# A change to a kernel

A Trainium2 kernel in raw Bass for eight cores. Each change is traced through the code before it is run; then its result is given, and at the end why.

## The inputs

The reference program's inputs, by name, type and shape, before any split over the cores:

~~~text
x: float32 [8, 112, 1024]
ctx_4096: float32 [8, 375, 1024]
L0_attn_W_in: float32 [4096, 1024]
L0_attn_conv_w: float32 [2048, 4]
L0_attn_conv_b: float32 [2048]
L0_attn_W_x: float32 [96, 2048]
L0_attn_W_dt: float32 [2048, 64]
L0_attn_b_dt: float32 [2048]
L0_attn_A_log: float32 [2048, 16]
L0_attn_D: float32 [2048]
L0_attn_W_out: float32 [1024, 2048]
L0_ffn_router_weight: float32 [64, 1024]
L0_ffn_router_bias: float32 [64]
L0_ffn_expert_bias: float32 [64, 1024]
~~~

## The kernel

This version passes the check below. Parts that the changes do not touch are left out, as marked.

~~~python
import concourse.bass as bass
from concourse import mybir
from contextlib import ExitStack
F32 = mybir.dt.float32
ALU = mybir.AluOpType
ACT = mybir.ActivationFunctionType
AX = mybir.AxisListType
NCORES = 8
L, H = 112, 1024
DI, NS, R, KC = 2048, 16, 64, 4
SK, E = 375, 64
P = 128
NI, NK = DI // P, H // P
HALF = H // 2
SSM = R + 2 * NS
SC = SK // 3
LN_EPS, RMS_EPS = 1e-5, 1e-6
LOG_EXP = "natural_log_exp_and_others"
GT = 4
NG = NI // GT
ST = 2
NU = 4
SUBS = NI // ST
UPS = NS // NU
UNITS = SUBS * UPS
# ... lines 26 to 56 stand in the diff
def decoder_layer(nc, x, ctx, ctx_t, w_in, w_out, w_x, w_dt, consts, means, w_router, b_router, e_bias, out):
    bc_rows = nc.dram_tensor("bc_rows", (2, NS * L), F32, kind="Internal").ap()
# ... lines 59 to 66 stand in the diff
        xn = sb("xn", [L, H])
        xnT = sb("xnT", [P, NK, L])
        xs = sb("xs", [P, NI, L])
        xd = sb("xd", [P, NI, L])
        wr = sb("wr", [P, SLOTS, NK * P])
        wx = sb("wx", [P, NI, SSM])
        wdt = sb("wdt", [R + 1, DI])
        cst = sb("cst", [P, NCONST])
        a_neg = sb("a_neg", [P, NI, NS])
        mean_w = sb("mean_w", [SSM, SSM])
        ident = sb("ident", [P, P])
        ssm = sb("ssm", [SSM, L])
        ssm_sq = sb("ssm_sq", [SSM, L])
        ssm_rs = sb("ssm_rs", [SSM, 2, L])
        ts = sb("ts", [R + 1, L])
        bc = sb("bc", [SSM, L])
        bc_all = sb("bc_all", [P, 2, NS, L])
# ... lines 84 to 95 stand in the diff
        rb = sb("rb", [P, E])
        eb = sb("eb", [E, H])
        ones = sb("ones", [P, 1])
        kmean = sb("kmean", [SC, 3])
        kmean_all = sb("kmean_all", [P, SK])
        logit = sb("logit", [L, E])
        eps = sb("eps", [P, 2])
        stats = sb("stats", [L, 3, 28])
        e_s = sb("e_s", [L, SK])
        eT = sb("eT", [SC, 3, L])
        sm = sb("sm", [L, 16])
        e_r = sb("e_r", [L, E])
        rest = sb("rest", [L, E])
        w_r = sb("w_r", [L, E])
        rT = sb("rT", [E, L])
        res = sb("res", [L, H])
        def const(name):
            at, n = CONST[name]
            return cst[:, at:at + n]
# ... lines 115 to 132 stand in the diff
        kT_in, kv_in, rw_in, eb_in = sem("kT_in"), sem("kv_in"), sem("rw_in"), sem("eb_in")
        w_used = sem("w_used")
        setup = sem("setup")
        ones_ready = sem("ones_ready")
        decay_zero = sem("decay_zero")
        stat = sem("stat")
        mv_ready, lv_ready, rs_ready, xn_ready = sem("mv_ready"), sem("lv_ready"), sem("rs_ready"), sem("xn_ready")
        xT_full = sem("xT_full")
# ... lines 141 to 153 stand in the diff
        out_done = sem("out_done")
        x1_ready, s_full, max_ready, e_ready, rec_ready = (sem(n) for n in ("x1_ready", "s_full", "max_ready", "e_ready", "rec_ready"))
        eT_full, eT_ready, pv_full, x2_ready = (sem(n) for n in ("eT_full", "eT_ready", "pv_full", "x2_ready"))
        l_full, rmax_ready, er_ready, top = (sem(n) for n in ("l_full", "rmax_ready", "er_ready", "top"))
        wr_ready, wT_full, wT_ready, wsum_ready = (sem(n) for n in ("wr_ready", "wT_full", "wT_ready", "wsum_ready"))
        kmean_ready, kmean_full, kmean_copied = sem("kmean_ready"), sem("kmean_full"), sem("kmean_copied")
        kT_centred, wsum_full, rw_centred = sem("kT_centred"), sem("wsum_full"), sem("rw_centred")
        last_hc, l_ready, esum_ready = sem("last_hc"), sem("l_ready"), sem("esum_ready")
# ... lines 162 to 169 stand in the diff
            return t[:, k * HALF:(k + 1) * HALF]
        def quarter(t, k):
            return t[:, k * QUARTER:(k + 1) * QUARTER]
        block = stack.enter_context(nc.Block())
        @block.sync
        def _(sp):
            def load_tile(n):
                kind, t = USES[n]
                src = {"x": w_in[t], "gate": w_in[(NI + t) % (2 * NI)], "out": w_out[t % NI]}[kind]
                if n >= SLOTS:
# ... lines 180 to 206 stand in the diff
            sp.dma_start(quarter(out, 3), quarter(res, 3)).then_inc(stored, 16)
            sp.wait_ge(stored, 48)
        @block.gpsimd
        def _(pool):
            pool.memset(ident[:, :], 0.0).then_inc(setup, 1)
            pool.memset(eps[:, 0:1], LN_EPS)
            pool.memset(eps[:, 1:2], RMS_EPS).then_inc(setup, 1)
# ... lines 214 to 220 stand in the diff
                d = dsk[:, tiles].unsqueeze(2).to_broadcast([P, GT, L])
                pool.tensor_tensor(xd[:, tiles, :], xs[:, tiles, :], d, ALU.mult).then_inc(xd_ready, 1)
            pool.wait_ge(const_in, 16)
            for g in range(NG):
                skip(g)
            pool.wait_ge(xd_ready, NG)
            for q in range(UNITS - 1):
                n0 = NU * (q % UPS)
                if q == 0:
                    pool.wait_ge(bc_copied, 2)
                elif q < UPS:
                    pool.wait_ge(bc_in[q - 1], 16)
                pool.wait_ge(scan_done, q + 1)
# ... lines 234 to 243 stand in the diff
                pool.tensor_tensor(kT[:, k, :], kT[:, k, :], kmean_all[:, :], ALU.add).then_inc(kT_centred, 1)
        @block.scalar
        def _(act):
            def norm_scale(k):
                act.wait_ge(mv_ready, k + 1)
                act.activation(stats[:, k, LOGV:LOGV + 1], stats[:, k, VAR:VAR + 1], ACT.Ln, bias=eps[0:L, 0:1]).then_inc(lv_ready, 1)
                act.wait_ge(lv_ready, k + 1)
                act.activation(stats[:, k, RSTD:RSTD + 1], stats[:, k, LOGV:LOGV + 1], ACT.Exp, scale=-0.5).then_inc(rs_ready, 1)
            def norm_columns(k):
                for p, (a, b) in enumerate(PIECES[k]):
# ... lines 254 to 265 left out
            def silu(i):
                act.wait_ge(conv_step, (KC - 1) * (i + 1))
                act.activation(xs[:, i, :], xs[:, i, :], ACT.Silu).then_inc(x_silu, 1)
            for i in range(NI):
                act.wait_ge(w_used, USE[("x", i)] + 1)
                act.activation(xs[:, i, :], XB[i % 4][:, 0:L], ACT.Identity, bias=cb[:, i:i + 1],
                               scale=cw[:, i, KC - 1:KC]).then_inc(conv_started, 1)
                if i:
                    silu(i - 1)
# ... lines 275 to 283 stand in the diff
            def soft_exp(p):
                act.wait_ge(z_abs, p + 1)
                act.activation(soft[:, 1, 0:dt_columns(p)], soft[:, 0, 0:dt_columns(p)], ACT.Exp, scale=-1.0).then_inc(z_exp, 1)
            def soft_log(p):
                act.wait_ge(z_exp, p + 1)
# ... lines 289 to 294 stand in the diff
            def gate_log(g):
                act.wait_ge(g_exp, g + 1)
                act.activation(gate[:, 1, :], gate[:, 0, :], ACT.Ln, bias=1.0).then_inc(g_log, 1)
            def gate_sigmoid(g):
                act.wait_ge(g_log, g + 1)
                if g:
                    act.wait_ge(sg_ready, g)
# ... lines 302 to 320 stand in the diff
            def y_rows(s):
# ... lines 322 to 358 stand in the diff
                if c:
                    act.wait_ge(kmean_ready, c)
# ... lines 361 to 380 stand in the diff
            act.dma_start(quarter(out, 2), quarter(res, 2)).then_inc(stored, 16)
        @block.tensor
        def _(pe):
            def turn(o, i, start=True, stop=True):
                k = i.shape[0]
                return pe.matmul(o, lhsT=i, rhs=ident[0:k, 0:k], start=start, stop=stop, is_transpose=True)
            def rows_turn(k, src, ready, p):
                pe.wait_ge(ready, p + 1)
                a, b = PIECES[k][p]
                for j in range(a, b):
                    last = turn(XNT[k][p][:, (j - a) * L:(j - a + 1) * L], src[:, j * P:(j + 1) * P])
# ... lines 392 to 396 left out
            def project(what, o, ks=range(NK)):
                w = weights(what) if ks[0] == 0 else wr[:, USE[what] % SLOTS, :]
                for k in ks:
                    last = pe.matmul(o, lhsT=w[:, k * P:(k + 1) * P], rhs=xnT[:, k, :], start=(k == 0), stop=(k == NK - 1))
                if ks[-1] == NK - 1:
                    last.then_inc(w_used, 1)
            def x_tile(i, ks=range(NK)):
                if i >= 4 and ks[0] == 0:
                    pe.wait_ge(conv_step, (KC - 1) * (i - 3))
# ... lines 406 to 472 stand in the diff
                if t < NI - ST and k == 1:
                    last.then_inc(w_used, 1)
            def router_sums():
                pe.wait_ge(rw_in, 32)
                for k in range(NK):
                    last = pe.matmul(OUT[1][:, 0:E], lhsT=ones[:, :].to_broadcast([P, P]), rhs=rw[:, k, :],
# ... lines 479 to 495 stand in the diff
                pe.wait_ge(xT_ready, p + 1)
                x_tile(0, range(a, b))
            for i in range(1, NI):
# ... lines 499 to 505 left out
            gate_tile(0, range(0, 5))
            for i in range(NI - 3, NI):
                ssm_tile(i)
            gate_tile(0, range(5, 8))
# ... lines 510 to 547 stand in the diff
            rows_turn(1, rows, x1_ready, 0)
            out_tile(NI - 1, [1])
            for p, (a, b) in enumerate(PIECES[1]):
# ... lines 551 to 557 stand in the diff
            router_sums()
            for c in range(3):
                pe.wait_ge(e_ready, min(c, 1) + 1)
                turn(ET[c][0:SC, 0:L], e_s[:, c * SC:(c + 1) * SC]).then_inc(eT_full, 1)
            for p, (at, n) in enumerate(((0, HALF), (HALF, QUARTER), (HALF + QUARTER, QUARTER))):
                for c in range(3):
# ... lines 564 to 566 left out
                    last = pe.matmul(PV[p][0:L, 0:n], lhsT=eT[:, c, :], rhs=kv[:, c, at:at + n],
                                     start=(c == 0), stop=(c == 2))
                last.then_inc(pv_full, 1)
            pe.wait_ge(rw_centred, 1)
            rows_turn(2, rows, x2_ready, 1)
            for p, (a, b) in enumerate(PIECES[2]):
                pe.wait_ge(xT_ready, BEFORE[2] + p + 1)
# ... lines 574 to 584 stand in the diff
                pe.matmul(MIX[p][0:L, 0:QUARTER], lhsT=rT[:, :], rhs=quarter(eb, p),
                          start=True, stop=True).then_inc(mix_full, 1)
        @block.vector
        def _(dve):
            def moments(k, p, columns):
                dve.bn_stats(stats[:, k, 6 * p:6 * p + 6], columns).then_inc(stat, 1)
            def norm_stats(k, pieces, total):
                dve.wait_ge(stat, total)
                dve.bn_aggr(stats[:, k, MEAN:VAR + 1], stats[:, k, 0:6 * pieces]).then_inc(mv_ready, 1)
# ... lines 594 to 600 left out
            for p in range(4):
                dve.tensor_scalar(quarter(xn, p), quarter(rows, p), stats[:, 0, MEAN:MEAN + 1], stats[:, 0, RSTD:RSTD + 1],
                                  ALU.subtract, ALU.mult).then_inc(xn_ready, 1)
            dve.wait_ge(a_exp, 1)
            dve.tensor_scalar(a_neg[:, :, :], a_neg[:, :, :], -1.0, None, ALU.mult).then_inc(a_ready, 1)
            dve.wait_ge(const_in, 16)
            for i in range(NI):
                dve.wait_ge(conv_started, i + 1)
                for back in range(1, KC):
                    if back > 1:
                        dve.wait_ge(conv_step, (KC - 1) * i + back - 1)
# ... lines 612 to 650 stand in the diff
                    dve.wait_ge(bc_in[q - 1], 16)
                if q >= DRIVES:
# ... lines 653 to 659 stand in the diff
                dve.wait_ge(decay_ready, q + 1)
                dve.wait_ge(drive_done, q + 1)
# ... lines 662 to 677 stand in the diff
                if q == UNITS - 1:
                    dve.wait_ge(scan_done, UNITS)
# ... lines 680 to 693 stand in the diff
                dve.tensor_tensor(half(rows, part), half(rows, part), OUT[part][0:L, :], ALU.add).then_inc(x1_ready, 1)
                dve.wait_ge(x1_ready, part + 1)
# ... lines 696 to 702 stand in the diff
            for c in range(3):
                dve.wait_ge(eT_full, c + 1)
                dve.tensor_copy(eT[:, c, :], ET[c][0:SC, 0:L]).then_inc(eT_ready, 1)
            dve.wait_ge(e_ready, 2)
            dve.tensor_tensor(sm[:, 1:2], sm[:, 10:11], sm[:, 11:12], ALU.add).then_inc(esum_ready, 1)
            dve.wait_ge(esum_ready, 1)
            dve.reciprocal(sm[:, 2:3], sm[:, 1:2]).then_inc(rec_ready, 1)
            dve.wait_ge(wsum_full, 1)
            dve.scalar_tensor_tensor(rw[:, :, :], OUT[1][:, 0:E].unsqueeze(1).to_broadcast([P, NK, E]), -1.0 / H, rw[:, :, :],
                                     ALU.mult, ALU.add).then_inc(rw_centred, 1)
            dve.wait_ge(rec_ready, 1)
            for p, (at, n) in enumerate(((0, HALF), (HALF, QUARTER), (HALF + QUARTER, QUARTER))):
                dve.wait_ge(pv_full, p + 1)
                dve.scalar_tensor_tensor(rows[:, at:at + n], PV[p][0:L, 0:n], sm[:, 2:3],
                                         rows[:, at:at + n], ALU.mult, ALU.add).then_inc(x2_ready, 1)
                dve.wait_ge(x2_ready, p + 1)
                for m in range(at // QUARTER, (at + n) // QUARTER):
                    moments(2, m, quarter(rows, m))
# ... lines 721 to 727 stand in the diff
            dve.wait_ge(top, 2)
            dve.tensor_scalar(sm[:, 3:4], sm[:, 8:9], -1.0, None, ALU.mult).then_inc(rmax_ready, 1)
            dve.match_replace(rest[:, :], sm[:, 8:16], logit[:, :], TAKEN).then_inc(top, 1)
            dve.wait_ge(top, 3)
            dve.wait_ge(er_ready, 1)
            dve.scalar_tensor_tensor(w_r[:, :], rest[:, :], TAKEN, e_r[:, :], ALU.is_equal, ALU.mult).then_inc(wr_ready, 1)
            dve.reciprocal(sm[:, 5:6], sm[:, 4:5]).then_inc(top, 1)
            dve.wait_ge(wr_ready, 1)
            dve.reduce_sum(sm[:, 7:8], w_r[:, :], AX.X).then_inc(wsum_ready, 1)
# ... lines 737 to 749 left out
def kernel(**inputs):
# ... lines 751 to 770 left out
    ctx_t = a["ctx_4096"].reshape(NCORES, SK, NK, P).transpose(0, 3, 2, 1)
# ... lines 772 to 775 left out
    args = [nc.dram_tensor(k, in_maps[0][k].shape, F32, kind="ExternalInput").ap() for k in order]
    args.append(nc.dram_tensor("out", (L, H), F32, kind="ExternalOutput").ap())
# ... lines 778 to 780 left out
~~~

## The check

Each version is built for the chip and then run in the instruction-level simulator with its race detector on. The run must end, and the outputs must be finite and agree with the reference within bounds. A version can fail by a data race, a semaphore race, a deadlock, NaN or inf, wrong values, a read of memory that it has not written, or a refusal by the build. The simulator fills memory that was never written with NaN and refuses most reads of bytes that still belong to an earlier tile.

## Change 1, to the kernel above

~~~diff
--- before.py
+++ after.py
@@ -26,31 +26,30 @@
 UPG = UNITS // NG
 W = GT * L
 LAG = 2
-DECAYS, DRIVES, STATES = 3, 3, 4
+DECAYS, DRIVES, STATES = 2, 3, 4
 SLOTS = 11
-GATE_AT = list(range(2 * GT)) + [11, 15, 19, 20]
-OUT_AT = [UPS * s + 8 + i for s in range(SUBS - 2) for i in range(ST)]
-JOBS = {}
-for _t, _u in enumerate(GATE_AT):
-    JOBS.setdefault(_u, []).append(("gate", GT + _t))
-for _t, _u in enumerate(OUT_AT):
-    JOBS.setdefault(_u, []).append(("out", _t))
-JOBS[UNITS] = [("out", t) for t in range(NI - 2 * ST, NI)]
-USES = [("x", t) for t in range(NI)] + [("gate", t) for t in range(GT)] + [j for u in sorted(JOBS) for j in JOBS[u]]
+USES = [("x", t) for t in range(NI)] + [("gate", t) for t in range(NI)] + [("out", t) for t in range(NI)]
 USE = {what: n for n, what in enumerate(USES)}
-AHEAD = NI + 2 * GT
+CONTEXT_AT = 2 * NI
 SSM_FROM = 6
 PIECES = [[(0, 2), (2, 4), (4, 6), (6, 8)], [(0, 4), (4, 8)], [(0, 4), (4, 6), (6, 8)]]
 BEFORE = [sum(len(p) for p in PIECES[:k]) for k in range(len(PIECES))]
 QUARTER = H // 4
 MEAN, VAR, LOGV, RSTD = range(24, 28)
-XD_POOL = [1, 2, 3, 4]
 TAKEN = -3.4028234663852886e38
 WARM = 5
-GATE_ACT = {1: 0, 5: 1, 9: 2, 21: 3}
-GATE_DVE = {3: 0, 7: 1, 11: 2, 23: 3}
-DT_PE, DT_ACT, DT_DVE = 2, 3, 5
-DT_PARTS = [(0, ST), (ST, GT)] + [(GT * g, GT * (g + 1)) for g in range(1, NG)]
+DT_PARTS = [(0, 2), (2, 4), (4, 8), (12, 16), (8, 12)]
+EARLY = 3
+GATE_TILES = {2: [4], 3: [5], 4: [6], 5: [7], 7: [8], 8: [9], 9: [10, 11], 11: [12], 12: [13], 13: [14], 14: [15]}
+DT_PE = {0: 1, 4: 2, 8: 3, 12: 4}
+OUT_TILES = {17 + t: t for t in range(NI - 2)}
+SOFT_ACT = {0: 1, 4: 2, 8: 3, 12: 4}
+LOG_ACT = {0: 1, 5: 2, 9: 3, 13: 4}
+COPY_ACT = {2: 1, 6: 2, 10: 3, 14: 4}
+STEP_DVE = {1: 1, 6: 2, 10: 3, 14: 4}
+DRIVE_DVE = {1: 1, 7: 2, 10: 3, 15: 4}
+GATE_ACT = {2: 0, 6: 1, 10: 2, 15: 3}
+GATE_DVE = {3: 0, 8: 1, 11: 2, 16: 3}
 CONST = {"conv_w": (0, NI * KC), "conv_b": (NI * KC, NI), "a_log": (NI * (KC + 1), NI * NS),
          "d_skip": (NI * (KC + 1 + NS), NI)}
 NCONST = NI * (KC + 2 + NS)
@@ -59,8 +58,8 @@
     with ExitStack() as stack:
         def sb(name, shape):
             return stack.enter_context(nc.sbuf_tensor(name, shape, F32))
-        def bank(name):
-            return stack.enter_context(nc.psum_tensor(name, [P, 512], F32))
+        def bank(name, banks=1):
+            return stack.enter_context(nc.psum_tensor(name, [P, 512 * banks], F32))
         def sem(name):
             return stack.enter_context(nc.semaphore(name))
         rows = sb("rows", [L, H])
@@ -84,12 +83,12 @@
         soft = sb("soft", [P, 3, W])
         gate = sb("gate", [P, 3, W])
         sg = sb("sg", [P, NI, L])
-        u = sb("u", [P, 2, GT, L])
-        decay = sb("decay", [P, DECAYS, NU, ST, L])
+        dt = sb("dt", [P, NI, L])
+        u_last = sb("u_last", [P, W])
         drv = sb("drv", [P, DRIVES, NU, ST, L])
         h = sb("h", [P, STATES, NU, ST, L])
         y_t = sb("y_t", [L, 2, ST * P])
-        v = sb("v", [P, 2, ST, L])
+        v = sb("v", [P, NI, L])
         kT = sb("kT", [P, NK, SK])
         kv = sb("kv", [SC, 3, H])
         rw = sb("rw", [P, NK, E])
@@ -115,18 +114,22 @@
         cw = const("conv_w").rearrange("p (i k) -> p i k", i=NI)
         cb = const("conv_b")
         dsk = const("d_skip")
-        Z = [bank("z0"), bank("z1")]
-        GB = bank("gate_bank")
-        Y = [bank("y0"), bank("y1")]
-        YT = bank("y_turned")
-        OUT = [bank("out0"), bank("out1")]
-        XB = [GB, OUT[1], YT, Y[1]]
-        XNT = [(Z[0], Z[1], OUT[0], Y[0]), (GB, YT), (GB, YT, Y[0])]
-        ET = (Z[0], GB, YT)
-        PV = (Y[0], Y[1], OUT[0])
-        MIX = (OUT[0], OUT[1], GB, YT)
-        DT_BANK = (Z[0], YT, Z[1], Z[0], Z[1])
-        GATE_BANK = [OUT[0], OUT[1], GB, GB]
+        D = [bank("decay0", 2), bank("decay1", 2)]
+        U, YB = bank("u"), bank("y")
+        M = [bank("shared0"), bank("shared1")]
+        DA, DB = [d[:, 0:512] for d in D], [d[:, 512:1024] for d in D]
+        decay = [d[:, 0:NU * ST * L].rearrange("p (n i t) -> p n i t", n=NU, i=ST) for d in D]
+        u = U[:, 0:W].rearrange("p (j t) -> p j t", j=GT)
+        Y, YT = YB[0:L, 0:ST * P], YB[:, ST * P:ST * (P + L)]
+        OUT = M
+        XB = [DA[0], DB[0], DA[1], DB[1]]
+        XNT = [(M[0], M[1], U, YB), (DA[1], DB[1]), (DA[1], DB[1], YB)]
+        KMEAN, SCORE, TURNED = DA[0], DB[0], DA[0]
+        ET = (DA[0], DA[1], DB[1])
+        PV = (YB, U, M[0])
+        MIX = (M[0], M[1], DA[1], DB[1])
+        DT_BANK = (M[0], M[0], M[1], M[0], M[1])
+        GATE_BANK = (M[1], M[0], M[1], M[0])
         x_in = [sem("x_in0"), sem("x_in1")]
         const_in, wx_in, wdt_in, mean_in = sem("const_in"), sem("wx_in"), sem("wdt_in"), sem("mean_in")
         w_in_sem = [sem(f"w_in{s}") for s in range(SLOTS)]
@@ -141,13 +144,13 @@
         xT_ready = sem("xT_ready")
         a_exp, a_ready = sem("a_exp"), sem("a_ready")
         conv_started, conv_step, x_silu = sem("conv_started"), sem("conv_step"), sem("x_silu")
-        xd_ready, xd_added = sem("xd_ready"), sem("xd_added")
+        xd_ready = sem("xd_ready")
         ssm_full, ssm_copied, sq_ready, mean_full = sem("ssm_full"), sem("ssm_copied"), sem("sq_ready"), sem("mean_full")
         ms_log, ms_rs, ts_ready, bc_ready = sem("ms_log"), sem("ms_rs"), sem("ts_ready"), sem("bc_ready")
         bc_full, bc_copied, bc_stored = sem("bc_full"), sem("bc_copied"), sem("bc_stored")
         bc_in = [sem(f"bc_in{c}") for c in range(1, UPS)]
         z_full, z_abs, z_exp, z_log = sem("z_full"), sem("z_abs"), sem("z_exp"), sem("z_log")
-        dt_ready, u_ready = sem("dt_ready"), sem("u_ready")
+        dt_ready, dt_copied, u_ready, u_moved = sem("dt_ready"), sem("dt_copied"), sem("u_ready"), sem("u_moved")
         g_exp, g_log, g_sig, sg_ready = sem("g_exp"), sem("g_log"), sem("g_sig"), sem("sg_ready")
         decay_ready, drive_done, scan_done, hc_done = sem("decay_ready"), sem("drive_done"), sem("scan_done"), sem("hc_done")
         summed, y_out, y_turned, v_ready = sem("summed"), sem("y_out"), sem("y_turned"), sem("v_ready")
@@ -162,8 +165,9 @@
         mix_full, res_ready, stored = (sem(n) for n in ("mix_full", "res_ready", "stored"))
         x3_ready = [sem("x3_ready0"), sem("x3_ready1")]
         def dt_part(tile):
-            part = [first <= tile < end for first, end in DT_PARTS].index(True)
-            return part, (tile - DT_PARTS[part][0]) * L
+            return [first <= tile < end for first, end in DT_PARTS].index(True)
+        def part_tiles(part):
+            return slice(*DT_PARTS[part])
         def dt_columns(part):
             return (DT_PARTS[part][1] - DT_PARTS[part][0]) * L
         def half(t, k):
@@ -180,27 +184,18 @@
                     sp.wait_ge(w_used, n - SLOTS + 1)
                 sp.dma_start(wr[:, n % SLOTS, :], src).then_inc(w_in_sem[n % SLOTS], 16)
             sp.dma_start(half(rows, 0), half(x, 0)).then_inc(x_in[0], 16)
-            def broadcast():
-                sp.wait_ge(bc_ready, 1)
-                sp.dma_start(bc_rows.rearrange("s (n t) -> (s n) t", n=NS), bc[R:SSM, :]).then_inc(bc_stored, 16)
-                sp.wait_ge(bc_stored, 16)
-                for c in range(1, UPS):
-                    part = bc_rows[:, c * NU * L:(c + 1) * NU * L]
-                    sp.dma_start(bc_all[:, :, c * NU:(c + 1) * NU, :].rearrange("p s n t -> p s (n t)"),
-                                 part.partition_broadcast(P)).then_inc(bc_in[c - 1], 16)
             for n in range(len(USES)):
-                if n == AHEAD:
-                    broadcast()
                 load_tile(n)
                 if n == SSM_FROM:
                     sp.dma_start(wx[:, :, :], w_x).then_inc(wx_in, 16)
                 if n == 11:
                     sp.dma_start(wdt[:, :], w_dt).then_inc(wdt_in, 16)
-            sp.dma_start(kv[:, :, :], ctx.rearrange("(c p) n -> p c n", p=SC)).then_inc(kv_in, 16)
-            sp.dma_start(kT[:, :, :], ctx_t).then_inc(kT_in, 16)
-            sp.dma_start(rw[:, :, :], w_router).then_inc(rw_in, 16)
-            sp.dma_start(rb[:, :], b_router[0, :].partition_broadcast(P)).then_inc(rw_in, 16)
-            sp.dma_start(eb[:, :], e_bias).then_inc(eb_in, 16)
+                if n == CONTEXT_AT:
+                    sp.dma_start(kv[:, :, :], ctx.rearrange("(c p) n -> p c n", p=SC)).then_inc(kv_in, 16)
+                    sp.dma_start(kT[:, :, :], ctx_t).then_inc(kT_in, 16)
+                    sp.dma_start(rw[:, :, :], w_router).then_inc(rw_in, 16)
+                    sp.dma_start(rb[:, :], b_router[0, :].partition_broadcast(P)).then_inc(rw_in, 16)
+                    sp.dma_start(eb[:, :], e_bias).then_inc(eb_in, 16)
             sp.wait_ge(res_ready, 2)
             sp.dma_start(half(out, 0), half(res, 0)).then_inc(stored, 16)
             sp.wait_ge(res_ready, 4)
@@ -214,7 +209,6 @@
             pool.wait_ge(setup, 2)
             pool.affine_select(out=ident[:, :], in_=ident[:, :], compare_op=ALU.not_equal, fill=1.0, base=0,
                                pattern=[[-1, P]], channel_multiplier=1).then_inc(setup, 1)
-            pool.memset(decay[:, :, :, :, 0:1].rearrange("p s n i t -> p (s n i) t"), 0.0).then_inc(decay_zero, 1)
             def skip(g):
                 pool.wait_ge(x_silu, GT * (g + 1))
                 tiles = slice(GT * g, GT * (g + 1))
@@ -234,10 +228,6 @@
                 c_n = bc_all[:, 1, n0:n0 + NU, :].unsqueeze(2).to_broadcast([P, NU, ST, L])
                 hc = h[:, q % STATES, :, :, :]
                 pool.tensor_tensor(hc, hc, c_n, ALU.mult).then_inc(hc_done, 1)
-                if q % UPS == 0 and q // UPS in XD_POOL:
-                    pool.wait_ge(hc_done, q + 1)
-                    first = h[:, q % STATES, 0, :, :]
-                    pool.tensor_tensor(first, first, xd[:, ST * (q // UPS):ST * (q // UPS + 1), :], ALU.add).then_inc(xd_added, 1)
             pool.wait_ge(kT_in, 16)
             pool.wait_ge(kmean_copied, 1)
             for k in range(NK):
@@ -275,9 +265,11 @@
             silu(NI - 1)
             act.preload_act_table_set(LOG_EXP)
             act.wait_ge(mean_full, 1)
-            act.activation(ssm_rs[:, 0, :], YT[0:SSM, 0:L], ACT.Ln, bias=eps[0:SSM, 1:2]).then_inc(ms_log, 1)
+            act.activation(ssm_rs[:, 0, :], M[0][0:SSM, 0:L], ACT.Ln, bias=eps[0:SSM, 1:2]).then_inc(ms_log, 1)
             act.wait_ge(ms_log, 1)
             act.activation(ssm_rs[:, 1, :], ssm_rs[:, 0, :], ACT.Exp, scale=-0.5).then_inc(ms_rs, 1)
+            act.wait_ge(bc_ready, 1)
+            act.dma_start(bc_rows.rearrange("s (n t) -> (s n) t", n=NS), bc[R:SSM, :]).then_inc(bc_stored, 16)
             def soft_abs(p):
                 act.wait_ge(z_full, p + 1)
                 act.activation(soft[:, 0, 0:dt_columns(p)], DT_BANK[p][:, 0:dt_columns(p)], ACT.Abs).then_inc(z_abs, 1)
@@ -289,6 +281,10 @@
                 if p:
                     act.wait_ge(dt_ready, p)
                 act.activation(soft[:, 2, 0:dt_columns(p)], soft[:, 1, 0:dt_columns(p)], ACT.Ln, bias=1.0).then_inc(z_log, 1)
+            def dt_copy(p):
+                act.wait_ge(dt_ready, p + 1)
+                act.copy(dt[:, part_tiles(p), :].rearrange("p i t -> p (i t)"),
+                         DT_BANK[p][:, 0:dt_columns(p)]).then_inc(dt_copied, 1)
             def gate_exp(g):
                 act.wait_ge(w_used, USE[("gate", GT * g + GT - 1)] + 1)
                 act.activation(gate[:, 0, :], GATE_BANK[g][:, 0:W], ACT.Exp, scale=-1.0).then_inc(g_exp, 1)
@@ -302,19 +298,18 @@
                 act.activation(gate[:, 2, :], gate[:, 1, :], ACT.Exp, scale=-1.0).then_inc(g_sig, 1)
             def bc_copy(s):
                 act.wait_ge(bc_full, s + 1)
-                act.copy(bc_all[:, s, 0:NU, :].rearrange("p n t -> p (n t)"),
-                         (Z[1], OUT[1])[s][:, 0:NU * L]).then_inc(bc_copied, 1)
+                act.copy(bc_all[:, s, 0:NU, :].rearrange("p n t -> p (n t)"), YB[:, 0:NU * L]).then_inc(bc_copied, 1)
             def decays(q, parts):
                 sub, n0 = q // UPS, NU * (q % UPS)
                 for part in parts:
                     n, i = part // ST, part % ST
                     tile = ST * sub + i
-                    p, at = dt_part(tile)
                     if part == 0:
-                        act.wait_ge(u_ready, p + 1)
+                        p = dt_part(tile)
+                        act.wait_ge(*((dt_copied, p) if p else (dt_ready, 1)))
                         if q >= DECAYS:
                             act.wait_ge(scan_done, q - DECAYS + 1)
-                    ins = act.activation(decay[:, q % DECAYS, n, i, 1:L], DT_BANK[p][:, at + 1:at + L], ACT.Exp,
+                    ins = act.activation(decay[q % DECAYS][:, n, i, 1:L], dt[:, tile, 1:L], ACT.Exp,
                                          scale=a_neg[:, tile, n0 + n:n0 + n + 1])
                     if part == NU * ST - 1:
                         ins.then_inc(decay_ready, 1)
@@ -322,37 +317,39 @@
                 act.wait_ge(summed, UPS * (s + 1))
                 if s >= 2:
                     act.wait_ge(y_turned, s - 1)
-                act.copy(y_t[:, s % 2, :], Y[s % 2][0:L, 0:ST * P]).then_inc(y_out, 1)
+                act.copy(y_t[:, s % 2, :], Y).then_inc(y_out, 1)
             soft_abs(0)
             soft_exp(0)
             soft_log(0)
-            for s in range(2):
-                bc_copy(s)
-            act.wait_ge(decay_zero, 1)
+            bc_copy(0)
+            act.wait_ge(decay_zero, 2)
             act.wait_ge(a_ready, 1)
-            decays(0, range(NU * ST))
+            decays(0, range(NU * ST // 2))
+            act.wait_ge(bc_stored, 16)
+            for c in range(1, UPS):
+                part = bc_rows[:, c * NU * L:(c + 1) * NU * L]
+                act.dma_start(bc_all[:, :, c * NU:(c + 1) * NU, :].rearrange("p s n t -> p s (n t)"),
+                              part.partition_broadcast(P)).then_inc(bc_in[c - 1], 16)
+            decays(0, range(NU * ST // 2, NU * ST))
+            bc_copy(1)
             for q in range(UNITS):
                 if q < UNITS - 1:
                     decays(q + 1, range(NU * ST // 2))
+                if q in COPY_ACT:
+                    dt_copy(COPY_ACT[q])
+                if q % UPS == 1 and q >= UPS:
+                    y_rows(q // UPS - 1)
+                if q in SOFT_ACT:
+                    soft_abs(SOFT_ACT[q])
+                    soft_exp(SOFT_ACT[q])
+                if q < UNITS - 1:
+                    decays(q + 1, range(NU * ST // 2, NU * ST))
+                if q in LOG_ACT:
+                    soft_log(LOG_ACT[q])
                 if q in GATE_ACT:
                     gate_exp(GATE_ACT[q])
-                if q - 1 in GATE_ACT:
-                    gate_log(GATE_ACT[q - 1])
-                if q % UPS == 2 and q >= UPS:
-                    y_rows(q // UPS - 1)
-                if q % UPG == DT_ACT and q // UPG < NG - 1:
-                    soft_abs(q // UPG + 2)
-                    soft_exp(q // UPG + 2)
-                if q < UNITS - 1:
-                    decays(q + 1, range(NU * ST // 2, NU * ST))
-                if q == 0:
-                    soft_abs(1)
-                    soft_exp(1)
-                    soft_log(1)
-                if q - 1 in GATE_ACT:
-                    gate_sigmoid(GATE_ACT[q - 1])
-                if q % UPG == DT_ACT + 1 and q // UPG < NG - 1:
-                    soft_log(q // UPG + 2)
+                    gate_log(GATE_ACT[q])
+                    gate_sigmoid(GATE_ACT[q])
             act.wait_ge(kv_in, 16)
             act.wait_ge(dt_ready, len(DT_PARTS))
             for c in range(3):
@@ -361,20 +358,20 @@
                 act.activation(soft[0:SC, :, :].rearrange("p s t -> p (s t)")[:, 0:H], kv[:, c, :], ACT.Identity,
                                scale=-1.0 / H, accum_out=kmean[:, c:c + 1]).then_inc(kmean_ready, 1)
             act.wait_ge(kmean_full, 1)
-            act.copy(kmean_all[:, :], Z[0][:, 0:SK]).then_inc(kmean_copied, 1)
+            act.copy(kmean_all[:, :], KMEAN[:, 0:SK]).then_inc(kmean_copied, 1)
             y_rows(SUBS - 1)
             norm_columns(1)
             norm_scale(1)
             act.wait_ge(max_ready, 1)
             for n, (a, b) in enumerate(((0, SC), (SC, SK))):
-                act.activation(e_s[:, a:b], Z[1][0:L, a:b], ACT.Exp, bias=sm[:, 0:1],
+                act.activation(e_s[:, a:b], SCORE[0:L, a:b], ACT.Exp, bias=sm[:, 0:1],
                                scale=stats[:, 1, RSTD:RSTD + 1], accum_out=sm[:, 10 + n:11 + n]).then_inc(e_ready, 1)
             norm_columns(2)
             norm_scale(2)
             act.wait_ge(rmax_ready, 1)
             act.activation(e_r[:, :], logit[:, :], ACT.Exp, bias=sm[:, 3:4], accum_out=sm[:, 4:5]).then_inc(er_ready, 1)
             act.wait_ge(wT_full, 1)
-            act.copy(rT[:, :], Z[0][0:E, 0:L]).then_inc(wT_ready, 1)
+            act.copy(rT[:, :], TURNED[0:E, 0:L]).then_inc(wT_ready, 1)
             act.wait_ge(wsum_ready, 4)
             act.activation(half(xn, 1), half(rows, 1), ACT.Identity, bias=sm[:, 9:10], scale=sm[:, 8:9]).then_inc(x3_ready[1], 1)
             act.wait_ge(res_ready, 3)
@@ -406,67 +403,69 @@
                 project(("x", i), XB[i % 4][:, 0:L], ks)
             def ssm_tile(i):
                 pe.wait_ge(x_silu, i + 1)
-                last = pe.matmul(Y[0][0:SSM, 0:L], lhsT=wx[:, i, :], rhs=xs[:, i, :], start=(i == 0), stop=(i == NI - 1))
+                last = pe.matmul(YB[0:SSM, 0:L], lhsT=wx[:, i, :], rhs=xs[:, i, :], start=(i == 0), stop=(i == NI - 1))
                 if i == NI - 1:
                     last.then_inc(ssm_full, 1)
             def gate_tile(t, ks=range(NK)):
                 g, j = t // GT, t % GT
-                if g == 1 and j == 0 and ks[0] == 0:
-                    pe.wait_ge(bc_copied, 2)
-                if g == 3 and j == 0 and ks[0] == 0:
-                    pe.wait_ge(sg_ready, 3)
+                if j == 0 and ks[0] == 0:
+                    if g == 1:
+                        pe.wait_ge(u_ready, 2)
+                        pe.wait_ge(dt_copied, 1)
+                    if g == 2:
+                        pe.wait_ge(u_ready, 3)
+                        pe.wait_ge(dt_copied, 2)
+                    if g == 3:
+                        pe.wait_ge(u_ready, EARLY + 1)
+                        pe.wait_ge(dt_copied, EARLY)
                 project(("gate", t), GATE_BANK[g][:, j * L:(j + 1) * L], ks)
             def dt_tiles(p):
-                if p >= 3:
-                    pe.wait_ge(decay_ready, UPG * (p - 2))
-                    pe.wait_ge(u_ready, p - 1)
-                for t in range(*DT_PARTS[p]):
-                    at = dt_part(t)[1]
-                    last = pe.matmul(DT_BANK[p][:, at:at + L], lhsT=wdt[:, t * P:(t + 1) * P], rhs=ts[:, :],
+                if p == 1:
+                    pe.wait_ge(dt_ready, 1)
+                if p >= 2:
+                    pe.wait_ge(sg_ready, p - 1)
+                for j, t in enumerate(range(*DT_PARTS[p])):
+                    last = pe.matmul(DT_BANK[p][:, j * L:(j + 1) * L], lhsT=wdt[:, t * P:(t + 1) * P], rhs=ts[:, :],
                                      start=True, stop=True)
                 last.then_inc(z_full, 1)
             def broadcast(s):
+                if s:
+                    pe.wait_ge(bc_copied, s)
                 for n in range(NU):
                     pick = ident[R:SSM, R + s * NS + n:R + s * NS + n + 1].to_broadcast([2 * NS, P])
-                    last = pe.matmul((Z[1], OUT[1])[s][:, n * L:(n + 1) * L], lhsT=pick, rhs=bc[R:SSM, :],
+                    last = pe.matmul(YB[:, n * L:(n + 1) * L], lhsT=pick, rhs=bc[R:SSM, :],
                                      start=True, stop=True)
                 last.then_inc(bc_full, 1)
             def sum_states(q):
                 sub = q // UPS
-                o = Y[sub % 2]
+                if q == 0:
+                    pe.wait_ge(bc_copied, 2)
                 if q % UPS == 0:
-                    if sub >= 2:
-                        pe.wait_ge(y_out, sub - 1)
-                    if sub in XD_POOL:
-                        pe.wait_ge(xd_added, XD_POOL.index(sub) + 1)
-                    else:
-                        pe.wait_ge(xd_ready, sub // 2 + 1)
-                        for i in range(ST):
-                            turn(o[0:L, i * P:(i + 1) * P], xd[:, ST * sub + i, :], start=(i == 0), stop=False)
+                    if sub:
+                        pe.wait_ge(v_ready, sub)
+                    pe.wait_ge(xd_ready, sub // 2 + 1)
+                    for i in range(ST):
+                        turn(Y[:, i * P:(i + 1) * P], xd[:, ST * sub + i, :], start=(i == 0), stop=False)
                 pe.wait_ge(*((hc_done, q + 1) if q < UNITS - 1 else (last_hc, 1)))
                 for n in range(NU):
                     for i in range(ST):
                         end = q % UPS == UPS - 1 and n == NU - 1 and i == ST - 1
-                        begin = q % UPS == 0 and n == 0 and i == 0 and sub in XD_POOL
-                        last = turn(o[0:L, i * P:(i + 1) * P], h[:, q % STATES, n, i, :], start=begin, stop=end)
+                        last = turn(Y[:, i * P:(i + 1) * P], h[:, q % STATES, n, i, :], start=False, stop=end)
                 last.then_inc(summed, 1)
             def y_back(s):
                 pe.wait_ge(y_out, s + 1)
-                if s == 0:
-                    pe.wait_ge(decay_ready, UPG)
-                if s:
-                    pe.wait_ge(v_ready, s)
                 for i in range(ST):
                     last = turn(YT[:, i * L:(i + 1) * L], y_t[:, s % 2, i * P:(i + 1) * P])
                 last.then_inc(y_turned, 1)
             def out_tile(t, parts=range(2)):
-                s, i = t // ST, t % ST
                 if t == 0:
-                    pe.wait_ge(sg_ready, 2)
+                    pe.wait_ge(sg_ready, NG)
+                    pe.wait_ge(u_ready, len(DT_PARTS))
+                    pe.wait_ge(dt_copied, len(DT_PARTS) - 1)
                 w = weights(("out", t))
-                pe.wait_ge(v_ready, s + 1)
+                pe.wait_ge(v_ready, t // ST + 1)
                 for k in parts:
-                    last = pe.matmul(OUT[k][0:L, :], lhsT=v[:, s % 2, i, :], rhs=w[:, k * HALF:(k + 1) * HALF],
+                    last = pe.matmul(OUT[k][0:L, :], lhsT=v[:, t, :], rhs=w[:, k * HALF:(k + 1) * HALF],
                                      start=(t == 0), stop=(t == NI - 1))
                     if t == NI - 1:
                         last.then_inc(out_done, 1)
@@ -479,17 +478,16 @@
                                      start=(k == 0), stop=(k == NK - 1))
                 last.then_inc(wsum_full, 1)
             def context_means():
-                pe.wait_ge(u_ready, NG)
-                pe.wait_ge(decay_ready, UPG * (NG - 1))
+                pe.wait_ge(scan_done, UNITS - 1)
                 pe.wait_ge(kmean_ready, 3)
                 for c in range(3):
-                    last = turn(Z[0][:, c * SC:(c + 1) * SC], kmean[:, c:c + 1].to_broadcast([SC, P]))
+                    last = turn(KMEAN[:, c * SC:(c + 1) * SC], kmean[:, c:c + 1].to_broadcast([SC, P]))
                 last.then_inc(kmean_full, 1)
             def keep_warm(count, o):
                 for _ in range(count):
                     pe.matmul(o[:, 0:P], lhsT=ident[:, :], rhs=ident[:, :], start=True, stop=True)
             pe.wait_ge(setup, 3)
-            keep_warm(10, Y[0])
+            keep_warm(10, YB)
             for p in range(len(PIECES[0])):
                 rows_turn(0, xn, xn_ready, p)
             for p, (a, b) in enumerate(PIECES[0]):
@@ -510,38 +508,38 @@
             gate_tile(1, range(0, 2))
             pe.wait_ge(mean_in, 16)
             pe.wait_ge(sq_ready, 1)
-            pe.matmul(YT[0:SSM, 0:L], lhsT=mean_w[:, :], rhs=ssm_sq[:, :], start=True, stop=True).then_inc(mean_full, 1)
+            pe.matmul(M[0][0:SSM, 0:L], lhsT=mean_w[:, :], rhs=ssm_sq[:, :], start=True, stop=True).then_inc(mean_full, 1)
             gate_tile(1, range(2, 7))
             pe.wait_ge(wdt_in, 16)
             pe.wait_ge(ones_ready, 2)
             pe.wait_ge(ts_ready, 1)
-            for p in range(2):
-                dt_tiles(p)
+            dt_tiles(0)
             pe.wait_ge(bc_ready, 1)
-            for s in range(2):
-                broadcast(s)
+            broadcast(0)
             gate_tile(1, range(7, 8))
-            gate_tile(2)
-            gate_tile(3)
-            for q in range(UNITS + 1):
-                if q % UPS == 3 and q // UPS >= 1:
+            gate_tile(2, range(0, 6))
+            broadcast(1)
+            gate_tile(2, range(6, 8))
+            for q in range(UNITS):
+                if q in DT_PE:
+                    dt_tiles(DT_PE[q])
+                if q == 0:
+                    gate_tile(3)
+                first = q >= UPS and q % UPS == 2
+                if q >= LAG and not first:
+                    sum_states(q - LAG)
+                for t in GATE_TILES.get(q, []):
+                    gate_tile(t)
+                if q in OUT_TILES:
+                    out_tile(OUT_TILES[q])
+                if q % UPS == 1 and q >= UPS:
                     y_back(q // UPS - 1)
-                if q % UPG == DT_PE and q // UPG < NG - 1:
-                    if q // UPG == 0:
-                        pe.wait_ge(bc_copied, 2)
-                    dt_tiles(q // UPG + 2)
-                if q >= LAG and q < UNITS:
+                if first:
                     sum_states(q - LAG)
-                for kind, t in JOBS.get(q, []):
-                    if q < UNITS:
-                        (gate_tile if kind == "gate" else out_tile)(t)
-            out_tile(NI - 4)
             sum_states(UNITS - 2)
             context_means()
             sum_states(UNITS - 1)
-            out_tile(NI - 3, [0])
             y_back(SUBS - 1)
-            out_tile(NI - 3, [1])
             for t in (NI - 2, NI - 1):
                 out_tile(t, [0])
             out_tile(NI - 2, [1])
@@ -551,7 +549,7 @@
                 pe.wait_ge(xT_ready, BEFORE[1] + p + 1)
                 for k in range(a, b):
                     pe.wait_ge(kT_centred, k + 1)
-                    last = pe.matmul(Z[1][0:L, 0:SK], lhsT=xnT[:, k, :], rhs=kT[:, k, :], start=(k == 0), stop=(k == NK - 1))
+                    last = pe.matmul(SCORE[0:L, 0:SK], lhsT=xnT[:, k, :], rhs=kT[:, k, :], start=(k == 0), stop=(k == NK - 1))
                     if k == 1:
                         rows_turn(1, rows, x1_ready, 1)
             last.then_inc(s_full, 1)
@@ -574,11 +572,11 @@
                 for k in range(a, b):
                     if k == 2:
                         rows_turn(2, rows, x2_ready, 2)
-                    last = pe.matmul(Z[1][0:L, 0:E], lhsT=xnT[:, k, :], rhs=rw[:, k, :], start=(k == 0), stop=(k == NK - 1))
+                    last = pe.matmul(SCORE[0:L, 0:E], lhsT=xnT[:, k, :], rhs=rw[:, k, :], start=(k == 0), stop=(k == NK - 1))
             last.then_inc(l_full, 1)
-            keep_warm(WARM, Y[0])
+            keep_warm(WARM, YB)
             pe.wait_ge(wr_ready, 1)
-            turn(Z[0][0:E, 0:L], w_r[:, :]).then_inc(wT_full, 1)
+            turn(TURNED[0:E, 0:L], w_r[:, :]).then_inc(wT_full, 1)
             pe.wait_ge(wT_ready, 1)
             pe.wait_ge(eb_in, 16)
             for p in range(4):
@@ -612,39 +610,48 @@
                     dve.scalar_tensor_tensor(xs[:, i, back:L], XB[i % 4][:, 0:L - back],
                                              cw[:, i, KC - 1 - back:KC - back], xs[:, i, back:L],
                                              ALU.mult, ALU.add).then_inc(conv_step, 1)
+            dve.wait_ge(conv_step, (KC - 1) * NI)
+            for s in range(DECAYS):
+                dve.memset(decay[s][:, :, :, 0:1].rearrange("p n i t -> p (n i) t"), 0.0).then_inc(decay_zero, 1)
             dve.wait_ge(ssm_full, 1)
-            dve.tensor_copy(ssm[:, :], Y[0][0:SSM, 0:L]).then_inc(ssm_copied, 1)
+            dve.tensor_copy(ssm[:, :], YB[0:SSM, 0:L]).then_inc(ssm_copied, 1)
             dve.wait_ge(ssm_copied, 1)
             dve.tensor_tensor(ssm_sq[:, :], ssm[:, :], ssm[:, :], ALU.mult).then_inc(sq_ready, 1)
             dve.wait_ge(ms_rs, 1)
             dve.tensor_tensor(ts[0:R, :], ssm[0:R, :], ssm_rs[0:R, 1, :], ALU.mult).then_inc(ts_ready, 1)
             dve.tensor_tensor(bc[R:SSM, :], ssm[R:SSM, :], ssm_rs[R:SSM, 1, :], ALU.mult).then_inc(bc_ready, 1)
             def step_sizes(p):
+                z = DT_BANK[p][:, 0:dt_columns(p)]
+                o = z if p else dt[:, part_tiles(p), :].rearrange("p i t -> p (i t)")
+                dve.wait_ge(z_log, p + 1)
+                dve.scalar_tensor_tensor(o, z, 0.0, soft[:, 2, 0:dt_columns(p)], ALU.max, ALU.add).then_inc(dt_ready, 1)
+            def drive_inputs(p):
                 first, end = DT_PARTS[p]
-                g, j = first // GT, first % GT
-                z = DT_BANK[p][:, 0:dt_columns(p)]
-                dve.wait_ge(z_log, p + 1)
-                dve.scalar_tensor_tensor(z, z, 0.0, soft[:, 2, 0:dt_columns(p)], ALU.max, ALU.add).then_inc(dt_ready, 1)
+                j = first % GT
+                z = DT_BANK[p][:, 0:dt_columns(p)] if p else dt[:, part_tiles(p), :].rearrange("p i t -> p (i t)")
+                o = u_last[:, :] if p == EARLY else U[:, j * L:(j + end - first) * L]
                 dve.wait_ge(dt_ready, p + 1)
-                if g >= 2:
-                    dve.wait_ge(drive_done, UPG * (g - 1))
-                dve.tensor_tensor(u[:, g % 2, j:j + end - first, :].rearrange("p i t -> p (i t)"), z,
-                                  xs[:, first:end, :].rearrange("p i t -> p (i t)"), ALU.mult).then_inc(u_ready, 1)
+                if p != EARLY and first // GT:
+                    dve.wait_ge(drive_done, UPG * (first // GT))
+                dve.tensor_tensor(o, z, xs[:, first:end, :].rearrange("p i t -> p (i t)"), ALU.mult).then_inc(u_ready, 1)
+            def move_early():
+                dve.wait_ge(u_ready, EARLY + 1)
+                dve.wait_ge(drive_done, UPG * (NG - 1))
+                dve.tensor_copy(U[:, 0:W], u_last[:, :]).then_inc(u_moved, 1)
             def silu_gate(g):
                 dve.wait_ge(g_sig, g + 1)
                 dve.tensor_tensor(sg[:, GT * g:GT * (g + 1), :].rearrange("p i t -> p (i t)"), GATE_BANK[g][:, 0:W],
                                   gate[:, 2, :], ALU.mult).then_inc(sg_ready, 1)
             def gated(s):
                 dve.wait_ge(y_turned, s + 1)
-                if s >= 2:
-                    dve.wait_ge(w_used, USE[("out", ST * (s - 2) + ST - 1)] + 1)
                 dve.wait_ge(sg_ready, s // 2 + 1)
-                dve.tensor_tensor(v[:, s % 2, :, :].rearrange("p i t -> p (i t)"), YT[:, 0:ST * L],
+                dve.tensor_tensor(v[:, ST * s:ST * (s + 1), :].rearrange("p i t -> p (i t)"), YT,
                                   sg[:, ST * s:ST * (s + 1), :].rearrange("p i t -> p (i t)"),
                                   ALU.mult).then_inc(v_ready, 1)
             def drive(q):
-                g, sub, n0 = q // UPG, q // UPS, NU * (q % UPS)
-                dve.wait_ge(u_ready, dt_part(ST * sub)[0] + 1)
+                sub, n0 = q // UPS, NU * (q % UPS)
+                p = dt_part(ST * sub)
+                dve.wait_ge(*((u_moved, 1) if p == EARLY else (u_ready, p + 1)))
                 if q == 0:
                     dve.wait_ge(bc_copied, 1)
                 elif q < UPS:
@@ -653,7 +660,7 @@
                     dve.wait_ge(scan_done, q - DRIVES + 1)
                 i0 = ST * (sub % 2)
                 dve.tensor_tensor(drv[:, q % DRIVES, :, :, :],
-                                  u[:, g % 2, i0:i0 + ST, :].unsqueeze(1).to_broadcast([P, NU, ST, L]),
+                                  u[:, i0:i0 + ST, :].unsqueeze(1).to_broadcast([P, NU, ST, L]),
                                   bc_all[:, 0, n0:n0 + NU, :].unsqueeze(2).to_broadcast([P, NU, ST, L]),
                                   ALU.mult).then_inc(drive_done, 1)
             def scan(q):
@@ -662,16 +669,27 @@
                 if q >= STATES:
                     dve.wait_ge(summed, q - STATES + 1)
                 dve.tensor_tensor_scan(h[:, q % STATES, :, :, :].rearrange("p n i t -> p (n i t)"),
-                                       decay[:, q % DECAYS, :, :, :].rearrange("p n i t -> p (n i t)"),
+                                       D[q % DECAYS][:, 0:NU * ST * L],
                                        drv[:, q % DRIVES, :, :, :].rearrange("p n i t -> p (n i t)"),
                                        0.0, ALU.mult, ALU.add).then_inc(scan_done, 1)
             step_sizes(0)
+            drive_inputs(0)
             drive(0)
             for q in range(UNITS):
+                if q in DRIVE_DVE and DRIVE_DVE[q] not in (1, EARLY):
+                    drive_inputs(DRIVE_DVE[q])
+                if q == UPG * (NG - 1) - 1:
+                    move_early()
                 if 0 < q < UNITS - 1:
                     drive(q + 1)
-                if q == UNITS - 1:
-                    gated(SUBS - 2)
+                if q in STEP_DVE:
+                    step_sizes(STEP_DVE[q])
+                if q in DRIVE_DVE and DRIVE_DVE[q] in (1, EARLY):
+                    drive_inputs(DRIVE_DVE[q])
+                if q in GATE_DVE:
+                    silu_gate(GATE_DVE[q])
+                if q % UPS == 2 and q >= UPS:
+                    gated(q // UPS - 1)
                 scan(q)
                 if q == 0:
                     drive(1)
@@ -680,14 +698,6 @@
                     hc = h[:, q % STATES, :, :, :]
                     dve.tensor_tensor(hc, hc, bc_all[:, 1, NS - NU:NS, :].unsqueeze(2).to_broadcast([P, NU, ST, L]),
                                       ALU.mult).then_inc(last_hc, 1)
-                if q == 1:
-                    step_sizes(1)
-                if q in GATE_DVE:
-                    silu_gate(GATE_DVE[q])
-                if q % UPG == DT_DVE and q // UPG < NG - 1:
-                    step_sizes(q // UPG + 2)
-                if q % UPS == 3 and 1 <= q // UPS < SUBS - 1:
-                    gated(q // UPS - 1)
             gated(SUBS - 1)
             for part in range(2):
                 dve.wait_ge(out_done, part + 1)
@@ -696,7 +706,7 @@
                 moments(1, part, half(rows, part))
             norm_stats(1, 2, 4)
             dve.wait_ge(s_full, 1)
-            dve.reduce_max(sm[:, 7:8], Z[1][0:L, 0:SK], AX.X, negate=True).then_inc(top, 1)
+            dve.reduce_max(sm[:, 7:8], SCORE[0:L, 0:SK], AX.X, negate=True).then_inc(top, 1)
             dve.wait_ge(top, 1)
             dve.wait_ge(rs_ready, 2)
             dve.tensor_tensor(sm[:, 0:1], sm[:, 7:8], stats[:, 1, RSTD:RSTD + 1], ALU.mult).then_inc(max_ready, 1)
@@ -721,7 +731,7 @@
             norm_stats(2, 4, 8)
             dve.wait_ge(l_full, 1)
             dve.wait_ge(rs_ready, 3)
-            dve.scalar_tensor_tensor(logit[:, :], Z[1][0:L, 0:E], stats[:, 2, RSTD:RSTD + 1], rb[0:L, :],
+            dve.scalar_tensor_tensor(logit[:, :], SCORE[0:L, 0:E], stats[:, 2, RSTD:RSTD + 1], rb[0:L, :],
                                      ALU.mult, ALU.add).then_inc(l_ready, 1)
             dve.wait_ge(l_ready, 1)
             dve.max(sm[:, 8:16], logit[:, :]).then_inc(top, 1)
~~~

### Trace

1. The diff in order.
- Constants: `DECAYS` 3→2, JOBS dropped, `USES` straight, new tables `DT_PARTS`, `EARLY`, `GATE_TILES`, `OUT_TILES` and so on.
- SBUF: `u`, `decay` and the two-slot `v` go; `dt`, `u_last` and a 16-tile `v` come.
- PSUM: two two-bank tensors `D`, plus `U`, `YB`, `M[0]`, `M[1]`; all aliases are remapped.
- Semaphores: `xd_added` goes; `dt_copied` and `u_moved` come; `decay_zero` moves to the vector queue.
- SP: context loads go to n == 32; the bc store and broadcast loads move to the scalar queue.
- Pool: the decay memset and the xd add go.
- Scalar: `dt_copy`, single-bank `bc_copy`, reordered unit loop.
- Tensor: new waits in `gate_tile`, `dt_tiles`, `sum_states`, `out_tile`; new unit loop.
- Vector: memsets into PSUM, `step_sizes` split from `drive_inputs`, `move_early`, new unit loop.
- Tail: Z banks renamed to KMEAN, SCORE, TURNED.

2. Space. Removed floats per partition: u 2·4·112 = 896, decay 3·896 = 2688, v 448; total 4032. Added: dt 1792, u_last 448, v 1792; total 4032. SBUF is unchanged. PSUM is 2+2+1+1+1+1 = 8 banks of 2 KiB, exactly the capacity.

3. Constants by hand: NI = 16, ST = 2, SUBS = 8, UPS = 16/4 = 4, UNITS = 32, NG = 4, UPG = 8.

4. Operands. `drive` takes `u` from PSUM and `bc_all` from SBUF. `scan` takes `D` from PSUM and `drv` from SBUF. `drive_inputs` takes z from PSUM (or `dt`) and `xs` from SBUF. Each has at most one PSUM input, as the PSUM page of the Trainium skill requires, and all PSUM writes are fp32.

5. Are the zero columns of D written before the scan, and after the x tiles leave? `dve.wait_ge(conv_step, (KC - 1) * NI)` is 48, all conv steps; each followed a `conv_started`, so scalar reads of XB are over too. Two memsets give `decay_zero` 2, and the scalar queue waits for 2. Closed.

6. M[0] and M[1] reuse. M[0]: mean, part 0, part 1, gate group 1, part 3, gate group 3, out. Part 0 follows `ts_ready`, which follows the Ln read. Part 1 waits `dt_ready` 1. Group 1 waits `u_ready` 2 and `dt_copied` 1; part 3 waits `sg_ready` 2; group 3 waits `u_ready` 4 and `dt_copied` 3. M[1]: group 0, part 2 (`sg_ready` 1), group 2 (`u_ready` 3, `dt_copied` 2), part 4 (`sg_ready` 3), then out with all three waits. PE writes are guarded.

7. Do the two readers of a dt part collide? `dt_copy(p)` on scalar and `drive_inputs(p)` on vector both wait `dt_ready` p+1 and read the same bank. For p = 1, `dt_copy` runs in scalar q = 2 after `decays(3)` has waited `scan_done` 2, and `drive_inputs(1)` precedes scan(1) on the FIFO vector queue, so it is ordered. For p = 3, both come at q = 10: `decays(11)` waited only `scan_done` 10, that is scan(9), while `drive_inputs(3)` precedes scan(10). Nothing orders the two reads of M[0]. The skill's PSUM page counts read against read by two engines on one bank and quadrant as a collision. This is a possible overlap, dependent on timing; whether a detector of races counts two reads is not shown.

8. U. Part 2 overwrites it after `drive_done` 8, part 4 after 16, `move_early` at q = 23 after 24; drive(23) was issued at q = 22. drive(24) waits `u_moved`. Tiles 8–11 wait `u_ready` 5. These agree with the DVE issue order 0, 1, 2, 3, 4.

9. YB holds Y and YT in one bank. First trip: PE q = 5 does sum_states(3), then y_back(0), which waits `y_out` 1; scalar `y_rows(0)` at q = 5 waits `summed` 4. Vector gated(0) at q = 6 makes `v_ready` 1. PE q = 6 then runs sum_states(4) behind `v_ready` 1. PE writes do not meet the scalar or vector reads. Closed for sub 0 and, by the same shift of four, for later subs.

10. Early progress. soft_abs(1) needs `z_full` 2, from `dt_tiles(1)` at PE q = 0, which needs `dt_ready` 1 from before the vector loop. dt_tiles(2) at q = 4 needs `sg_ready` 1, vector q = 3, behind scalar gate 0 at q = 2, which needs `w_used` 20 (gate tile 3 at PE q = 0). scan(8) waits `summed` 5, PE q = 6, which needs gated(0), issued before scan(6). dt_tiles(3) at q = 8 needs `sg_ready` 2, vector q = 8, before scan(8). No cycle here.

11. Out tiles against v. `OUT_TILES = {17 + t: t for t in range(NI - 2)}` places tile t at PE unit 17 + t, and `out_tile` waits `pe.wait_ge(v_ready, t // ST + 1)`. The only increments of `v_ready` are in `gated(s)`, one each, at vector units 6, 10, …, 30 for s = 0 to 6, then s = 7 after the loop.
- t = 0, q = 17: needs 1, available since unit 6.
- t = 8, q = 25: needs 5, that is gated(4) at unit 22, whose y_back(4) was at PE q = 21. Fine.
- t = 10, q = 27: needs 6, gated(5), with y_back(5) at PE q = 25. Fine.
- t = 12, q = 29: needs 12 // 2 + 1 = 7, so gated(6).

12. Can `v_ready` reach 7 before PE passes out_tile(12)? gated(6) begins `dve.wait_ge(y_turned, s + 1)`, that is 7. The seventh `y_turned` comes from y_back(6). PE calls `y_back(q // UPS - 1)` when q % 4 == 1, so y_back(6) is at q = 29. In the loop body the line `if q in OUT_TILES: out_tile(OUT_TILES[q])` stands above `if q % UPS == 1 and q >= UPS: y_back(...)`. At q = 29 the tensor queue therefore waits for `v_ready` 7 in out_tile(12) before issuing y_back(6).

13. Is there any way out? gated(7) follows gated(6) in the vector queue, and no other queue increments `v_ready` or `y_turned`. The wait is unconditional. The cycle is PE out_tile(12) → `v_ready` 7 → gated(6) → `y_turned` 7 → y_back(6) → behind out_tile(12) on the PE queue. It closes on every schedule. The earlier units with q % 4 == 1 escape because 17 + t lags: at q = 25 the tile needs 5 while y_back(5) feeds 6. Tiles advance one per unit, two per v step, against one v step per four units, so the slack runs out at q = 29.

14. Remaining places. `context_means` waits `scan_done` 31 before reusing D's first bank, and KMEAN is the decay0 bank; unit 31 uses decay1. The last scan's D[1] bank is reused only after later results. On SP, n = 32 needs `w_used` 22, reached in the gate tiles, so the context loads do not block.

15. Weighing. The certain fault is the cycle at PE unit 29: the tensor engine stops there, then vector at unit 30, and the output is never stored. The unordered pair of reads at unit 10 is met earlier in time but is two reads, and depends on overlap, so it ranks second. The forecast is a run that never ends.

Verdict before the run: it deadlocks (chance of passing: 3 in 100).

### Result

The version failed with a data race.

~~~text
PsumBankConflict: PSUM bank conflict (core 0): DVE READ(shared1) and the earlier Activation READ(shared1) both use PSUM bank 7, partitions 0-31, and nothing orders them: the earlier instruction is Activation instruction #125 and engine DVE is only synchronized with Activation instructions through #120.
Prior Instruction I-452 : ACT TensorCopy wait:S[dt_ready]>=3 out=[dt.float32@dt_set+448:[[1792, 128], [1, 448]]] in=[dt.float32@shared1_set:[[512, 128], [1, 448]]]  update:S[dt_copied]++1
Current Instruction I-1905 : DVE TensorTensor wait:S[drive_done]>=8 out=[dt.float32@u_set:[[512, 128], [1, 448]]] in=[dt.float32@shared1_set:[[512, 128], [1, 448]], dt.float32@xs_set+448:[[1792, 128], [1, 448]]] op=AluOpType.mult  update:S[u_ready]++1
~~~

## Trying a fix

Step 7 found this unordered pair of reads for part 3; the message shows it on `shared1`, `M[1]`, for part 2: `dt_copy(2)` at scalar unit 6, `drive_inputs(2)` at vector unit 7. `drive_inputs` must wait for `dt_copied`, except for part 1. Steps 12 and 13 give the hidden deadlock, mended too.

~~~diff
--- before.py
+++ after.py
@@ -531,8 +531,8 @@
                 for t in GATE_TILES.get(q, []):
                     gate_tile(t)
+                if q % UPS == 1 and q >= UPS:
+                    y_back(q // UPS - 1)
                 if q in OUT_TILES:
                     out_tile(OUT_TILES[q])
-                if q % UPS == 1 and q >= UPS:
-                    y_back(q // UPS - 1)
                 if first:
                     sum_states(q - LAG)
@@ -632,4 +632,6 @@
                 o = u_last[:, :] if p == EARLY else U[:, j * L:(j + end - first) * L]
                 dve.wait_ge(dt_ready, p + 1)
+                if p >= 2:
+                    dve.wait_ge(dt_copied, p)
                 if p != EARLY and first // GT:
                     dve.wait_ge(drive_done, UPG * (first // GT))
~~~

Counts 2, 3 and 4 of `dt_copied` come at scalar units 6, 10 and 14, before anything that needs the vector work behind the new waits, so no cycle forms. Part 1 stays ordered through `scan_done` 2; a wait there would deadlock. With `y_back(6)` ahead of `out_tile(12)`, `gated(6)` can run. `y_back(6)` needs only `sum_states(27)`, already issued. The left-out lines and the remapped tail banks remain the risk. Chance of passing: 83 in 100.

The patched version passed the check.

The pass confirms that the added order removes the reported fault and leaves no cycle. The patch cures it; the vector queue gives up running ahead of the copy in parts 2 to 4. The swap was not tested alone, nor the version run on a chip. "must wait" is too strong: `dt_copy(3)` could wait for `u_ready` 4 instead. Part 1 is not the only exception: part 0 has no `dt_copy`, and its multiply reads `dt`, so it needs no such wait either. "needs only `sum_states(27)`" is false: `y_rows(6)` also waits for `y_turned` 5, and it stands behind the first half of `decays(30)`, which waits for `scan_done` 29.

## Why change 1 failed

The PSUM page of the Trainium skill decides it: two engines on one bank and quadrant conflict, read against read included; on a chip, overlapping reads would raise `PSUM_COLLISION` and mostly return wrong data, but whether they would overlap is not run. Before the change, `decays` read the finished step sizes only after `act.wait_ge(u_ready, p + 1)`, so after the vector read; the change replaced that wait, and the new scalar reader of the bank, `dt_copy(p)`, waits only for `dt_ready` p+1, for which `drive_inputs(p)` waits too.

The trace in hindsight. Step 7 had the rule and the right two functions but tried only p = 1 and p = 3. For p = 2 and p = 4 the copies fall at units 6 and 14 and the multiplies at 7 and 15, before the scan of that unit, so both pairs are unordered. The p = 3 finding was right.

The step then closed with "whether a detector of races counts two reads is not shown", after citing a page that counts them. Step 15 repeated that and called the pair dependent on overlap. The check looks for a missing order, which the semaphores settle without timing, and it was met at unit 7, long before unit 29.

The cycle of steps 11 to 13 stands by the code, but no run showed it: the race stopped the first run, and the patched version issues `y_back(6)` ahead of `out_tile(12)`.

To carry over. When a change gives a PSUM bank a second reading engine, check for every part that the two reads are ordered, directly or through other waits as in part 1, because one semaphore that releases both readers does not order them. Rank such a pair by where it is met in program order, ahead of a later deadlock.
